# A change to a kernel

A Trainium2 kernel in Tile for eight cores. Each change is traced through the code before it is run; then its result is given, and at the end why.

## The inputs

From the reference program:

~~~python
kernel_name = 'mk_vit_tower_d1_tok_img1024_r4_a7ff59'
~~~

The reference program's inputs, by name, type and shape, before any split over the cores:

~~~text
x: bfloat16 [64, 3, 64, 64]
L0_tok_W1: bfloat16 [768, 256]
L0_tok_b1: bfloat16 [256]
L0_tok_W2: bfloat16 [256, 256]
L0_tok_b2: bfloat16 [256]
L0_attn_B_w: bfloat16 [64, 256]
L0_attn_C_w: bfloat16 [256, 64]
L0_attn_gate_w: bfloat16 [256, 256]
L0_attn_gate_b: bfloat16 [256]
L0_attn_log_decay: bfloat16 [256]
L0_ffn_rW1: bfloat16 [256, 512]
L0_ffn_rb1: bfloat16 [512]
L0_ffn_rW2: bfloat16 [512, 4]
L0_ffn_rb2: bfloat16 [4]
L0_ffn_We1: bfloat16 [4, 256, 1024]
L0_ffn_be1: bfloat16 [4, 1024]
L0_ffn_We2: bfloat16 [4, 1024, 256]
L0_ffn_be2: bfloat16 [4, 256]
~~~

## The kernel

This version passes the check below.

~~~python
import math
from contextlib import ExitStack
import concourse.bass as bass
import concourse.tile as tile
from concourse import mybir
from concourse.libnrt import (
    PhysicalAddress,
    get_dma_mask_from_physical,
    logical_to_physical_core_id,
)
from concourse.masks import make_identity
BF = mybir.dt.bfloat16
F32 = mybir.dt.float32
FR = mybir.dt.float32r
ALU = mybir.AluOpType
ACT = mybir.ActivationFunctionType
ET = mybir.EngineType
AX = mybir.AxisListType
P = 128
E = 4
EPS = 1e-5
def input_shard_spec() -> dict[str, tuple]:
    return {"x": (("core_a", "core_b", "hbm"), None, None, None)}
def kernel(tc: tile.TileContext, ins: dict, outs: list) -> None:
    nc = tc.nc
    out = outs[0]
    with (
        tc.tile_pool(name="w", bufs=1) as wp,
        tc.tile_pool(name="a", bufs=1) as ap,
        tc.tile_pool(name="ps", bufs=1, space=bass.MemoryType.PSUM) as pp,
        tc.manual_schedule(engines={ET.PE, ET.Activation, ET.DVE, ET.Pool, ET.SP}),
        ExitStack() as stack,
    ):
        gath = wp.tile([P, 7, 256], BF, name="gath")
        def open_cc():
            return stack.enter_context(
                tc.collective(replica_groups=[list(range(8))], shared_outs=[gath[:]], sems=1)
            )
        res, cc = _compute(nc, wp, ap, pp, ins, gath, open_cc)
        (recv,) = cc.sems
        rows = out[:, :, :].rearrange("b l d -> (b l) d")
        nc.sync.dma_start(out=rows[0:128, :], in_=res[:])
        for arm in tc.SwitchCoreId([ET.Pool], n=128):
            rank = arm.logical % 8
            root = PhysicalAddress.from_phys(
                logical_to_physical_core_id(arm.logical - rank, arm.node_id_4, trn_type="TRN2")
            )
            if rank == 0:
                total = 0
                for r in range(1, 8):
                    src = logical_to_physical_core_id(arm.logical + r, arm.node_id_4, trn_type="TRN2")
                    total += bin(get_dma_mask_from_physical(src, int(arm) % 128)).count("1")
                cc.wait_entry_barrier(synchronizes=[gath[:]])
                cc.wait_inc(recv, total, acquire=[gath[:]])
            else:
                dst_phys = logical_to_physical_core_id(arm.logical - rank, arm.node_id_4, trn_type="TRN2")
                cc.remote_dma(
                    gath[:, rank - 1, :],
                    res[:],
                    remote_sem=recv,
                    pid=root.pnc,
                    routing_id=root.rid,
                    dma_engine_mask=get_dma_mask_from_physical(int(arm) % 128, dst_phys),
                )
        nc.sync.dma_start(out=rows[128:1024, :].rearrange("(r p) d -> p r d", p=P), in_=gath[:])
def _compute(nc, wp, ap, pp, ins, gath, open_cc):
    x = ins["x"]
    W1, b1, W2, b2 = (ins["L0_tok_" + k] for k in ("W1", "b1", "W2", "b2"))
    Bw, Cw, gw = ins["L0_attn_B_w"], ins["L0_attn_C_w"], ins["L0_attn_gate_w"]
    gb, ld = ins["L0_attn_gate_b"], ins["L0_attn_log_decay"]
    rW1, rb1, rW2, rb2 = (ins["L0_ffn_" + k] for k in ("rW1", "rb1", "rW2", "rb2"))
    We1, be1, We2, be2 = (ins["L0_ffn_" + k] for k in ("We1", "be1", "We2", "be2"))
    pe, dve, act, pool, sp = nc.tensor, nc.vector, nc.scalar, nc.gpsimd, nc.sync
    wz = wp.tile([P, P], BF, name="wz")
    dve.memset(wz[:], 0.0)
    ones = wp.tile([P, P], BF, name="ones")
    dve.memset(ones[:], 1.0)
    be1r = wp.tile([P, P], BF, name="be1r")
    dve.memset(be1r[:], 0.0)
    warm = ap.tile([1, 1], F32, name="warm")
    act.activation(out=warm[:], in_=ones[0:1, 0:1], func=ACT.Silu)
    rw2c = wp.tile([P, 16], BF, name="rw2c")
    rb1c = wp.tile([P, 4], BF, name="rb1c")
    be2r = wp.tile([P, 256], BF, name="be2r")
    act.copy(out=be2r[:], in_=wz[:, 0:1].to_broadcast([P, 256]))
    b2r = wp.tile([P, 257], FR, name="b2r")
    act.copy(out=b2r[:], in_=wz[:, 0:1].to_broadcast([P, 257]))
    onesr = wp.tile([P, P], FR, name="onesr")
    act.copy(out=onesr[:], in_=ones[:])
    identf = wp.tile([P, P], F32, name="identf")
    make_identity(nc, identf[:])
    xv = x[:, :, :, :].flatten().rearrange("(p h f) -> h p f", p=96, h=2)
    xs = [wp.tile([96, 512], BF, name=f"xs{ph}") for ph in range(2)]
    for ph in range(2):
        sp.dma_start(out=xs[ph][:], in_=xv[ph])
    w1s = [wp.tile([P, 3, 256], BF, name=f"w1s{ph}") for ph in range(2)]
    W1v = W1[:, :].rearrange("(c ph p) d -> ph p c d", ph=2, p=P)
    sp.dma_start(out=w1s[0][:], in_=W1v[0])
    sp.dma_start(out=w1s[1][:], in_=W1v[1])
    w2s = wp.tile([P, 2, 256], BF, name="w2s")
    sp.dma_start(out=w2s[:], in_=W2[:, :].rearrange("(k p) d -> p k d", p=P))
    b2s = wp.tile([1, 256], BF, name="b2s")
    pool.dma_start(out=b2s[:], in_=b2[:].unsqueeze(0))
    ldc = wp.tile([P, 2], BF, name="ldc")
    pool.dma_start(out=ldc[:], in_=ld[:].rearrange("(c p) -> p c", p=P))
    b1c = wp.tile([P, 2], BF, name="b1c")
    pool.dma_start(out=b1c[:], in_=b1[:].rearrange("(c p) -> p c", p=P))
    pool.dma_start(out=be1r[0:32, :], in_=be1[:, :].rearrange("e (k p) -> (e k) p", p=P))
    pool.dma_start(out=rb1c[:], in_=rb1[:].rearrange("(n i) -> n i", i=4))
    cs = wp.tile([P, 2, 64], BF, name="cs")
    sp.dma_start(out=cs[:], in_=Cw[:, :].rearrange("(k p) s -> p k s", p=P))
    gws = wp.tile([P, 2, 256], BF, name="gws")
    sp.dma_start(out=gws[:], in_=gw[:, :].rearrange("(k p) d -> p k d", p=P))
    bs = wp.tile([P, 256], BF, name="bs")
    sp.dma_start(out=bs[:], in_=Bw[:, :].unsqueeze(0).to_broadcast([2, 64, 256]))
    gbb = wp.tile([P, 256], BF, name="gbb")
    rw1s = wp.tile([P, 2, 512], BF, name="rw1s")
    sp.dma_start(out=rw1s[:], in_=rW1[:, :].rearrange("(k p) d -> p k d", p=P))
    sp.dma_start(out=gbb[:], in_=gb[:].partition_broadcast(P))
    sp.dma_start(out=rw2c[:], in_=rW2[:, :].rearrange("(n i) e -> n (i e)", i=4))
    rb2b = wp.tile([P, 4], BF, name="rb2b")
    we1s = [wp.tile([P, 2, 1024], BF, name=f"we1_{e}") for e in range(E)]
    we2s = [wp.tile([P, 8, 256], BF, name=f"we2_{e}") for e in range(E)]
    def load_e(t, src, e):
        sp.dma_start(out=t[e][:], in_=src[e].rearrange("(k p) d -> p k d", p=P))
    load_e(we1s, We1, 0)
    sp.dma_start(out=rb2b[:], in_=rb2[:].partition_broadcast(P))
    sp.dma_start(out=be2r[0:4, :], in_=be2[:, :])
    for e in range(1, E):
        load_e(we1s, We1, e)
        load_e(we2s, We2, e - 1)
    load_e(we2s, We2, 3)
    ltf = wp.tile([P, P], F32, name="ltf")
    pool.memset(ltf[:], 0.5)
    pool.affine_select(
        out=ltf[:], in_=ltf[:], compare_op=ALU.is_gt, fill=0.0, base=0,
        pattern=[[1, P]], channel_multiplier=-1,
    )
    pool.affine_select(
        out=ltf[:], in_=ltf[:], compare_op=ALU.is_ge, fill=0.0, base=0,
        pattern=[[-16, 8], [0, 16]], channel_multiplier=1,
    )
    ebase = wp.tile([P, 4], F32, name="ebase")
    pool.memset(ebase[:], math.e)
    mhalf = wp.tile([P, 1], F32, name="mhalf")
    pool.memset(mhalf[:], -0.5)
    lgp = ap.tile([P, 8], F32, name="lgp")
    pool.memset(lgp[:], -3.0e38)
    pw = ap.tile([P, 2, 16], F32, name="pw")
    pool.memset(pw[:], 1.0)
    ident = wp.tile([P, P], BF, name="ident")
    dve.tensor_copy(out=ident[:], in_=identf[:])
    identr = wp.tile([P, P], FR, name="identr")
    ct = ap.tile([P, 256], BF, name="ct")
    dve.memset(ct[:], 0.0)
    dve.memset(gath[:], 0.0)
    def bank(tag, shape, name, dt=F32):
        return pp.tile(shape, dt, tag=tag, bufs=1, name=name)
    def spin(n, cols=128, tag="c1"):
        wps = bank(tag, [P, 512], "wps")
        for _ in range(n):
            pe.matmul(wps[:, 0:cols], lhsT=wz[:, 0:128], rhs=wz[:, 0:cols], start=True, stop=True)
    spin(20)
    xq = ap.tile([96, 2, 4, P], BF, name="xq")
    xT = ap.tile([P, 2, 4, 96], BF, name="xT")
    for ph in range(2):
        for gh in range(2):
            g2 = slice(gh * 2, gh * 2 + 2)
            (act.copy if ph and gh else dve.tensor_copy)(
                out=xq[:, ph, g2].rearrange("r g (p q) -> r g p q", p=8),
                in_=xs[ph][:].rearrange("r (p g q) -> r g p q", p=8, g=4)[:, g2],
            )
    for ph in range(2):
        for gh in range(2):
            xps = bank(("b0", "b1", "a2", "a3")[ph * 2 + gh], [P, 2, 96], "xps", BF)
            for g in range(2):
                pe.transpose(xps[:, g, :], xq[:, ph, gh * 2 + g, :], ident[:96, :96])
            dve.tensor_copy(out=xT[:, ph, gh * 2 : gh * 2 + 2], in_=xps[:])
    xTv = xT[:].rearrange("p h g (b c y) -> p h c b y g", c=3, y=4)
    h = bank("c0", [P, 258], "h")
    act.activation(out=h[:, 0:1], in_=wz[:, 0:1], func=ACT.Copy, bias=math.sqrt(256.0 * EPS))
    bm = ap.tile([1, 1], F32, name="bm")
    bj = ap.tile([1, 256], F32, name="bj")
    act.activation(out=bj[:], in_=b2s[:], func=ACT.Copy, scale=-1.0 / 256, accum_out=bm[:])
    act.activation(out=b2r[0:1, 0:256], in_=b2s[:], func=ACT.Identity, bias=bm[:])
    act.copy(out=b2r[0:1, 256:257], in_=bm[:])
    dve.tensor_scalar(out=identr[:], in0=identf[:], scalar1=16.0, scalar2=None, op0=ALU.mult)
    cwT = ap.tile([P, P], BF, name="cwT")
    dve.memset(cwT[:], 0.0)
    th = ap.tile([P, 2], F32, name="th")
    act.activation(out=th[:], in_=ldc[:], func=ACT.Tanh, scale=0.5)
    wm = ap.tile([P, 2], F32, name="wm")
    wj = ap.tile([P, 2, 256], BF, name="wj")
    for k in range(2):
        dve.tensor_scalar(
            out=wj[:, k], in0=w2s[:, k, :], scalar1=-1.0 / 256, scalar2=0.0, op0=ALU.mult, op1=ALU.add,
            accum_out=wm[:, k : k + 1],
        )
    w2c = wp.tile([P, 2, 257], FR, name="w2c")
    for k in range(2):
        dve.tensor_scalar(
            out=w2c[:, k, 0:256], in0=w2s[:, k, :], scalar1=wm[:, k : k + 1], scalar2=None, op0=ALU.add
        )
    h1T = ap.tile([P, 2, P], FR, name="h1T")
    hps = [bank(f"a{m}", [P, P], f"hps{m}") for m in range(2)]
    for ph in range(2):
        for m in range(2):
            for c in range(3):
                pe.matmul(
                    hps[m][:], lhsT=w1s[ph][:, c, m * P : (m + 1) * P], rhs=xTv[:, ph, c],
                    start=(ph == 0 and c == 0), stop=(ph == 1 and c == 2),
                )
    for m in range(2):
        act.activation(out=h1T[:, m, :], in_=hps[m][:], func=ACT.Silu, bias=b1c[:, m : m + 1])
    hTp = [bank(f"b{m}", [P, P], f"hTp{m}") for m in range(2)]
    pe.matmul(h[:, 1:258], lhsT=onesr[:], rhs=b2r[:], start=True, stop=False)
    for m in range(2):
        pe.matmul(hTp[m][:], lhsT=b2r[:, m * P : (m + 1) * P], rhs=onesr[:], start=True, stop=False)
    cps = bank("a2", [P, P], "cps", BF)
    pe.transpose(cps[:], cs[:].rearrange("p k s -> p (k s)"), ident[:])
    for k in range(2):
        dve.tensor_copy(out=ct[k * 64 : k * 64 + 64, k * P : (k + 1) * P], in_=cps[k * 64 : k * 64 + 64, :])
    def gate_t(c):
        t = bank(("a3", "a0")[c], [P, 256], "gps", BF)
        for k in range(2):
            pe.transpose(t[:, k * P : (k + 1) * P], gws[:, k, c * P : (c + 1) * P], ident[:])
        return t
    mgg = [wp.tile([P, 256], FR, name=f"mgg{c}") for c in range(2)]
    mgb = [wp.tile([P, 256], FR, name=f"mgb{c}") for c in range(2)]
    for c in range(2):
        gps = gate_t(c)
        (act.copy if c else dve.tensor_copy)(out=mgg[c][:], in_=gps[:])
    dec = pw[:, :, 1:2]
    pool.tensor_scalar(out=dec, in0=th[:].unsqueeze(2), scalar1=0.5, scalar2=0.5, op0=ALU.mult, op1=ALU.add)
    pool.tensor_tensor(out=pw[:, :, 2:3], in0=dec, in1=dec, op=ALU.mult)
    pool.tensor_copy(out=w2c[:, :, 256:257], in_=wm[:].unsqueeze(2))
    for w in (2, 4, 8):
        n = min(2 * w, 15) - w
        pool.tensor_tensor(
            out=pw[:, :, w + 1 : w + 1 + n], in0=pw[:, :, 1 : 1 + n],
            in1=pw[:, :, w : w + 1].to_broadcast([P, 2, n]), op=ALU.mult,
        )
    pwt = ap.tile([P, 2, 8, 16], F32, name="pwt")
    pool.tensor_copy(out=pwt[:], in_=pw[:].unsqueeze(2).to_broadcast([P, 2, 8, 16]))
    for c in range(2):
        pe.matmul(h[:, 1:258], lhsT=h1T[:, c, :], rhs=w2c[:, c, :], start=False, stop=(c == 1))
    for m in range(2):
        for c in range(2):
            pe.matmul(
                hTp[m][:], lhsT=w2c[:, c, m * P : (m + 1) * P], rhs=h1T[:, c, :], start=False, stop=(c == 1),
            )
    ve1 = ap.tile([P, 1], F32, name="ve1")
    sqj = ap.tile([P, 258], F32, name="sqj")
    act.activation(
        out=sqj[:, 0:257], in_=h[:, 0:257], func=ACT.Square, scale=1.0 / 16, accum_out=ve1[:]
    )
    hT = ap.tile([P, 2, P], FR, name="hT")
    dve.tensor_copy(out=hT[:, 0], in_=hTp[0][:])
    act.copy(out=hT[:, 1], in_=hTp[1][:])
    mps = [bank(f"a{q + 1}", [P, 256], f"mps{q}") for q in range(2)]
    for q in (0, 1):
        pe.matmul(mps[q][:], lhsT=bs[:, q * P : (q + 1) * P], rhs=ct[:], start=True, stop=True)
    dve.tensor_copy(out=mgb[0][:], in_=mps[0][:])
    act.copy(out=mgb[1][:], in_=mps[1][:])
    rs1 = ap.tile([P, 1], F32, name="rs1")
    pool.tensor_tensor(out=rs1[:], in0=ve1[:], in1=mhalf[:], op=ALU.pow)
    lt = wp.tile([P, P], FR, name="lt")
    rw1r = wp.tile([P, 2, 512], FR, name="rw1r")
    pool.tensor_copy(out=rw1r[:], in_=rw1s[:])
    rb1f = wp.tile([P, 512], FR, name="rb1f")
    rb1b = wp.tile([P, 4, P], BF, name="rb1b")
    rw2b = wp.tile([P, 16, P], BF, name="rw2b")
    def bcast(i, tag):
        t = bank(tag, [P, 8, P], "rw2p", BF)
        for j in range(8):
            pe.transpose(t[:, j], rw2c[:, i * 8 + j : i * 8 + j + 1].to_broadcast([P, P]), ident[:])
        return t
    aps = bank("c1", [P, 256], "aps")
    for c in range(2):
        pe.transpose(aps[:, c * P : (c + 1) * P], pwt[:, c].rearrange("p b l -> p (b l)"), identf[:])
    atab = ap.tile([P, 256], F32, name="atab")
    act.copy(out=atab[:], in_=aps[:])
    act.activation(out=lt[:], in_=ltf[:], func=ACT.Copy, scale=rs1[:])
    bgg = bank("a3", [P, 256], "bgg")
    for c in range(2):
        pe.matmul(bgg[:], lhsT=hT[:, c, :], rhs=mgg[c][:], start=(c == 0), stop=(c == 1))
    bgb = bank("a0", [P, 256], "bgb")
    for c in range(2):
        pe.matmul(bgb[:], lhsT=hT[:, c, :], rhs=mgb[c][:], start=(c == 0), stop=(c == 1))
    hb = ap.tile([P, 257], F32, name="hb")
    act.copy(out=hb[:], in_=h[:, 1:258])
    hmean = hb[:, 256:257]
    bep = bank("b1", [P, P], "bep", BF)
    pe.transpose(bep[:], be1r[:], ident[:])
    be1c = wp.tile([P, 32], BF, name="be1c")
    act.copy(out=be1c[:], in_=bep[:, 0:32])
    rbp = bank("b0", [P, 4, P], "rbp", BF)
    for i in range(4):
        pe.transpose(rbp[:, i], rb1c[:, i : i + 1].to_broadcast([P, P]), ident[:])
    bc0 = bcast(0, "c1")
    v = ap.tile([P, 256], FR, name="v")
    gl = ap.tile([P, 256], F32, name="gl")
    seen = ap.tile([P, 4], F32, name="seen")
    dve.tensor_copy(out=seen[:, 0:1], in_=gbb[:, 0:1])
    dve.tensor_copy(out=seen[:, 1:2], in_=rs1[:])
    dve.scalar_tensor_tensor(
        out=gl[:], in0=bgg[:], scalar=rs1[:], in1=gbb[:], op0=ALU.mult, op1=ALU.add
    )
    halves = [slice(0, P), slice(P, 256)]
    for q in halves:
        dve.tensor_tensor(out=v[:, q], in0=bgb[:, q], in1=atab[:, q], op=ALU.mult)
    dve.tensor_copy(out=rb1b[:], in_=rbp[:])
    cc = open_cc()
    pool.tensor_copy(out=rb1f[:].rearrange("p (n i) -> p i n", i=4), in_=rb1b[:])
    gate = ap.tile([P, 256], F32, name="gate")
    act.activation(out=gate[:], in_=gl[:], func=ACT.Tanh, scale=0.5)
    act.activation(out=warm[:], in_=ones[0:1, 0:1], func=ACT.Gelu)
    hsp = [bank(t, [P, P], "hsp") for t in ("b1", "a0")]
    for i, q in enumerate(halves):
        pe.matmul(hsp[i][:], lhsT=lt[:], rhs=v[:, q], start=True, stop=True)
    dve.tensor_copy(out=seen[:, 2:3], in_=gate[:, 0:1])
    y = ap.tile([P, 256], F32, name="y")
    s2 = ap.tile([P, 2], F32, name="s2")
    for i, q in enumerate(halves):
        dve.scalar_tensor_tensor(
            out=y[:, q], in0=gate[:, q], scalar=1.0, in1=hsp[i][:], op0=ALU.add, op1=ALU.mult,
            accum_out=s2[:, i : i + 1],
        )
    h2x = ap.tile([P, 257], F32, name="h2x")
    h2 = h2x[:, 0:256]
    dve.tensor_tensor(out=h2[:, halves[0]], in0=y[:, halves[0]], in1=hb[:, halves[0]], op=ALU.add)
    negm = ap.tile([P, 1], F32, name="negm")
    dve.tensor_scalar(
        out=negm[:], in0=s2[:, 0:1], scalar1=s2[:, 1:2], scalar2=-1.0 / 256, op0=ALU.add, op1=ALU.mult
    )
    dve.tensor_tensor(out=h2[:, halves[1]], in0=y[:, halves[1]], in1=hb[:, halves[1]], op=ALU.add)
    def sel(k, c0, n):
        return ident[:k, c0 : c0 + n].unsqueeze(2).to_broadcast([k, n, P])
    lps = {}
    for i, tag in enumerate(("a1", "a2", "a3", "a0")):
        lp = bank(tag, [P, 4, P], "lp")
        pe.matmul(lp[:], lhsT=be1r[:], rhs=sel(P, i * 4, 4), start=True, stop=False)
        lps[i] = lp
    bc2 = bank("b0", [P, 8, P], "rw2p", BF)
    def bcast2(js):
        for j in js:
            pe.transpose(bc2[:, j], rw2c[:, 8 + j : 9 + j].to_broadcast([P, P]), ident[:])
    bcast2(range(4))
    x2u = [bank(t, [P, P], "x2u") for t in ("b1", "c0")]
    ve2 = ap.tile([P, 1], F32, name="ve2")
    act.activation(out=h2x[:, 256:257], in_=negm[:], func=ACT.Copy, scale=-1.0, bias=math.sqrt(256.0 * EPS))
    act.activation(out=sqj[:, 0:257], in_=h2x[:], func=ACT.Square, bias=negm[:], accum_out=ve2[:])
    act.copy(out=rw2b[:, 0:8], in_=bc0[:])
    h2c = ap.tile([P, 256], FR, name="h2c")
    for q in halves:
        dve.tensor_scalar(out=h2c[:, q], in0=h2[:, q], scalar1=negm[:], scalar2=None, op0=ALU.add)
    rs2 = ap.tile([P, 1], F32, name="rs2")
    pool.tensor_tensor(out=rs2[:], in0=ve2[:], in1=mhalf[:], op=ALU.pow)
    for c in range(2):
        pe.matmul(x2u[c][:], lhsT=h2c[:, c * P : (c + 1) * P], rhs=identr[:], start=True, stop=True)
    bcast2(range(4, 8))
    x2r = ap.tile([P, 2, P], FR, name="x2r")
    dve.tensor_copy(out=x2r[:, 0], in_=x2u[0][:])
    dve.tensor_copy(out=x2r[:, 1], in_=x2u[1][:])
    act.copy(out=rw2b[:, 8:12], in_=bc2[:, 0:4])
    dg = ap.tile([P, P], FR, name="dg")
    dve.tensor_scalar(out=dg[:], in0=identr[:], scalar1=rs2[:], scalar2=None, op0=ALU.mult)
    dgs = ap.tile([P, P], FR, name="dgs")
    dve.tensor_scalar(
        out=dgs[:], in0=identf[:], scalar1=rs2[:], scalar2=ve2[:], op0=ALU.mult, op1=ALU.mult
    )
    rhp = bank("b1", [P, 512], "rhp")
    pe.matmul(rhp[:], lhsT=x2r[:, 0, :], rhs=rw1r[:, 0, :], start=True, stop=False)
    pe.matmul(rhp[:], lhsT=x2r[:, 1, :], rhs=rw1r[:, 1, :], start=False, stop=False)
    x2p = [bank(t, [P, P], "x2p") for t in ("c1", "c0")]
    for c in range(2):
        pe.matmul(x2p[c][:], lhsT=h2c[:, c * P : (c + 1) * P], rhs=dg[:], start=True, stop=True)
    x2b = ap.tile([P, 2, P], BF, name="x2b")
    dve.tensor_copy(out=x2b[:, 0], in_=x2p[0][:])
    act.copy(out=x2b[:, 1], in_=x2p[1][:])
    dve.tensor_copy(out=rw2b[:, 12:16], in_=bc2[:, 4:8])
    pe.matmul(rhp[:], lhsT=dgs[:], rhs=rb1f[:], start=False, stop=True)
    h2m = ap.tile([P, 256], F32, name="h2m")
    dve.tensor_scalar(out=h2m[:], in0=h2, scalar1=hmean, scalar2=None, op0=ALU.subtract)
    hTe = {}
    def l1(e, b, between=None):
        lp = lps.pop(e * 2 + b)
        for j, c in [(i // 2, i % 2) for i in range(8)] if e + b else [(i % 4, i // 4) for i in range(8)]:
            col = (b * 4 + j) * P
            if between is not None and j == 2 and c == 0:
                between()
            pe.matmul(
                lp[:, j, :], lhsT=we1s[e][:, c, col : col + P], rhs=x2b[:, c, :],
                start=False, stop=(j == 3 and c == 1), skip_group_check=(e >= 2),
            )
        if b == 0:
            t = ap.tile([P, 8, P], BF, tag="hTe", bufs=2, name="hTe")
            hTe[e] = t
        act.activation(out=hTe[e][:, b * 4 : b * 4 + 4, :], in_=lp[:], func=ACT.Gelu)
    def preload(i):
        lp = bank(("a1", "a2", "a3", "a0")[i % 4], [P, 4, P], "lp")
        act.copy(out=lp[:], in_=be1c[:, i * 4 : i * 4 + 4].unsqueeze(2).to_broadcast([P, 4, P]))
        lps[i] = lp
    def l2(e, tag, lo=0, hi=256, between=None):
        yo = bank(tag, [P, hi - lo], "yo")
        for j in range(8):
            if j == 3 and between is not None:
                between()
            pe.matmul(yo[:], lhsT=hTe[e][:, j, :], rhs=we2s[e][:, j, lo:hi], start=(j == 0), stop=(j == 7))
        return yo
    rh = ap.tile([P, 512], F32, name="rh")
    act.activation(out=rh[:], in_=rhp[:], func=ACT.Gelu, scale=rs2[:])
    l1(0, 0)
    l1(0, 1)
    preload(4)
    l1(1, 0)
    preload(5)
    l1(1, 1)
    preload(6)
    preload(7)
    yo0 = l2(0, "b0")
    lgq = ap.tile([P, 4], F32, name="lgq")
    lgj = [ap.tile([P, 4, P], F32, name=f"lgj{e}") for e in range(E)]
    rw2v = rw2b[:].rearrange("p (i e) n -> p e i n", e=4)
    rhv = rh[:].rearrange("p (n i) -> p i n", i=4)
    for e in range(E):
        dve.scalar_tensor_tensor(
            out=lgj[e][:], in0=rhv, scalar=1.0, in1=rw2v[:, e], op0=ALU.mult, op1=ALU.mult,
            accum_out=lgq[:, e : e + 1],
        )
    dve.tensor_tensor(out=lgp[:, 0:4], in0=lgq[:], in1=rb2b[:], op=ALU.add)
    top = ap.tile([P, 8], F32, name="top")
    dve.max(out=top[:], in_=lgp[:])
    dl = ap.tile([P, 4], F32, name="dl")
    dve.tensor_scalar(out=dl[:], in0=lgp[:, 0:4], scalar1=top[:, 0:1], scalar2=None, op0=ALU.subtract)
    ex = ap.tile([P, 4], F32, name="ex")
    pool.tensor_tensor(out=ex[:], in0=ebase[:], in1=dl[:], op=ALU.pow)
    ssum = ap.tile([P, 1], F32, name="ssum")
    dve.tensor_reduce(out=ssum[:], in_=ex[:], axis=AX.X, op=ALU.add)
    rsum = ap.tile([P, 1], F32, name="rsum")
    dve.reciprocal(out=rsum[:], in_=ssum[:])
    cw0 = ap.tile([P, 4], F32, name="cw0")
    dve.scalar_tensor_tensor(
        out=cw0[:], in0=lgp[:, 0:4], scalar=top[:, 1:2], in1=ex[:], op0=ALU.is_ge, op1=ALU.mult
    )
    cw = ap.tile([P, 4], F32, name="cw")
    dve.tensor_scalar(out=cw[:], in0=cw0[:], scalar1=rsum[:], scalar2=None, op0=ALU.mult)
    res = ap.tile([P, 256], BF, name="res")
    def accum(yo, e, prev, out_t, lo=0, hi=256):
        dve.scalar_tensor_tensor(
            out=out_t, in0=yo[:], scalar=cw[:, e : e + 1], in1=prev[:, lo:hi], op0=ALU.mult, op1=ALU.add
        )
    acc = [ap.tile([P, 256], F32, name=f"acc{i}") for i in range(4)]
    l1(2, 0)
    l1(2, 1)
    yo1 = l2(1, "b1")
    l1(3, 0)
    cwp = bank("a1", [4, P], "cwp")
    l1(3, 1, lambda: pe.transpose(cwp[:], cw[:], identf[:]))
    accum(yo0, 0, h2m, acc[0][:])
    dve.tensor_copy(out=cwT[0:4, :], in_=cwp[:])
    accum(yo1, 1, acc[0], acc[1][:])
    bp = bank("a2", [P, 256], "bp")
    yo2 = l2(2, "c0", between=lambda: pe.matmul(bp[:], lhsT=cwT[:], rhs=be2r[:], start=True, stop=True))
    dve.tensor_tensor(out=acc[2][:], in0=bp[:], in1=acc[1][:], op=ALU.add)
    accum(yo2, 2, acc[2], acc[3][:])
    yo3 = l2(3, "b0", 0, 192)
    accum(yo3, 3, acc[3], res[:, 0:192], 0, 192)
    yo4 = l2(3, "c1", 192, 256)
    accum(yo4, 3, acc[3], res[:, 192:256], 192, 256)
    return res, cc
~~~

## The check

Each version is built for the chip and then run in the instruction-level simulator with its race detector on. The run must end, and the outputs must be finite and agree with the reference within bounds. A version can fail by a data race, a semaphore race, a deadlock, NaN or inf, wrong values, a read of memory that it has not written, or a refusal by the build. The simulator fills memory that was never written with NaN and refuses most reads of bytes that still belong to an earlier tile. Tile gives a tile its slot at its first write; tiles of one tag take their slots in the order in which the code first writes them, while other ready work may be reordered; a deadlock over slots is found when the kernel is built.

## Change 1, to the kernel above

~~~diff
--- before.py
+++ after.py
@@ -129,17 +129,9 @@
     for e in range(1, E):
         load_e(we1s, We1, e)
         load_e(we2s, We2, e - 1)
-    load_e(we2s, We2, 3)
-    ltf = wp.tile([P, P], F32, name="ltf")
-    pool.memset(ltf[:], 0.5)
-    pool.affine_select(
-        out=ltf[:], in_=ltf[:], compare_op=ALU.is_gt, fill=0.0, base=0,
-        pattern=[[1, P]], channel_multiplier=-1,
-    )
-    pool.affine_select(
-        out=ltf[:], in_=ltf[:], compare_op=ALU.is_ge, fill=0.0, base=0,
-        pattern=[[-16, 8], [0, 16]], channel_multiplier=1,
-    )
+    last = We2[E - 1].rearrange("(k p) d -> p k d", p=P)
+    for j in (0, 4):
+        sp.dma_start(out=we2s[E - 1][:, j : j + 4], in_=last[:, j : j + 4])
     ebase = wp.tile([P, 4], F32, name="ebase")
     pool.memset(ebase[:], math.e)
     mhalf = wp.tile([P, 1], F32, name="mhalf")
@@ -263,23 +255,35 @@
     dve.tensor_copy(out=mgb[0][:], in_=mps[0][:])
     act.copy(out=mgb[1][:], in_=mps[1][:])
     rs1 = ap.tile([P, 1], F32, name="rs1")
+    ltf = wp.tile([P, P], F32, name="ltf")
+    pool.memset(ltf[:], 0.5)
+    pool.affine_select(
+        out=ltf[:], in_=ltf[:], compare_op=ALU.is_gt, fill=0.0, base=0,
+        pattern=[[1, P]], channel_multiplier=-1,
+    )
+    pool.affine_select(
+        out=ltf[:], in_=ltf[:], compare_op=ALU.is_ge, fill=0.0, base=0,
+        pattern=[[-16, 8], [0, 16]], channel_multiplier=1,
+    )
     pool.tensor_tensor(out=rs1[:], in0=ve1[:], in1=mhalf[:], op=ALU.pow)
     lt = wp.tile([P, P], FR, name="lt")
     rw1r = wp.tile([P, 2, 512], FR, name="rw1r")
-    pool.tensor_copy(out=rw1r[:], in_=rw1s[:])
-    rb1f = wp.tile([P, 512], FR, name="rb1f")
+    for k in range(2):
+        pool.tensor_copy(
+            out=rw1r[:, k].rearrange("p (i n) -> p i n", i=4), in_=rw1s[:, k].rearrange("p (n i) -> p i n", i=4)
+        )
     rb1b = wp.tile([P, 4, P], BF, name="rb1b")
     rw2b = wp.tile([P, 16, P], BF, name="rw2b")
-    def bcast(i, tag):
-        t = bank(tag, [P, 8, P], "rw2p", BF)
-        for j in range(8):
+    def bcast(t, i, js):
+        for j in js:
             pe.transpose(t[:, j], rw2c[:, i * 8 + j : i * 8 + j + 1].to_broadcast([P, P]), ident[:])
-        return t
     aps = bank("c1", [P, 256], "aps")
     for c in range(2):
         pe.transpose(aps[:, c * P : (c + 1) * P], pwt[:, c].rearrange("p b l -> p (b l)"), identf[:])
     atab = ap.tile([P, 256], F32, name="atab")
     act.copy(out=atab[:], in_=aps[:])
+    hb = ap.tile([P, 257], F32, name="hb")
+    act.copy(out=hb[:], in_=h[:, 1:258])
     act.activation(out=lt[:], in_=ltf[:], func=ACT.Copy, scale=rs1[:])
     bgg = bank("a3", [P, 256], "bgg")
     for c in range(2):
@@ -287,17 +291,15 @@
     bgb = bank("a0", [P, 256], "bgb")
     for c in range(2):
         pe.matmul(bgb[:], lhsT=hT[:, c, :], rhs=mgb[c][:], start=(c == 0), stop=(c == 1))
-    hb = ap.tile([P, 257], F32, name="hb")
-    act.copy(out=hb[:], in_=h[:, 1:258])
     hmean = hb[:, 256:257]
     bep = bank("b1", [P, P], "bep", BF)
     pe.transpose(bep[:], be1r[:], ident[:])
     be1c = wp.tile([P, 32], BF, name="be1c")
-    act.copy(out=be1c[:], in_=bep[:, 0:32])
     rbp = bank("b0", [P, 4, P], "rbp", BF)
     for i in range(4):
         pe.transpose(rbp[:, i], rb1c[:, i : i + 1].to_broadcast([P, P]), ident[:])
-    bc0 = bcast(0, "c1")
+    bc0 = bank("c1", [P, 8, P], "rw2p", BF)
+    bcast(bc0, 0, range(5))
     v = ap.tile([P, 256], FR, name="v")
     gl = ap.tile([P, 256], F32, name="gl")
     seen = ap.tile([P, 4], F32, name="seen")
@@ -311,13 +313,14 @@
         dve.tensor_tensor(out=v[:, q], in0=bgb[:, q], in1=atab[:, q], op=ALU.mult)
     dve.tensor_copy(out=rb1b[:], in_=rbp[:])
     cc = open_cc()
-    pool.tensor_copy(out=rb1f[:].rearrange("p (n i) -> p i n", i=4), in_=rb1b[:])
     gate = ap.tile([P, 256], F32, name="gate")
     act.activation(out=gate[:], in_=gl[:], func=ACT.Tanh, scale=0.5)
-    act.activation(out=warm[:], in_=ones[0:1, 0:1], func=ACT.Gelu)
+    act.copy(out=be1c[:], in_=bep[:, 0:32])
+    act.copy(out=rw2b[:, 0:8], in_=bc0[:])
     hsp = [bank(t, [P, P], "hsp") for t in ("b1", "a0")]
     for i, q in enumerate(halves):
         pe.matmul(hsp[i][:], lhsT=lt[:], rhs=v[:, q], start=True, stop=True)
+    bcast(bc0, 0, range(5, 8))
     dve.tensor_copy(out=seen[:, 2:3], in_=gate[:, 0:1])
     y = ap.tile([P, 256], F32, name="y")
     s2 = ap.tile([P, 2], F32, name="s2")
@@ -330,8 +333,11 @@
     h2 = h2x[:, 0:256]
     dve.tensor_tensor(out=h2[:, halves[0]], in0=y[:, halves[0]], in1=hb[:, halves[0]], op=ALU.add)
     negm = ap.tile([P, 1], F32, name="negm")
-    dve.tensor_scalar(
+    pool.tensor_scalar(
         out=negm[:], in0=s2[:, 0:1], scalar1=s2[:, 1:2], scalar2=-1.0 / 256, op0=ALU.add, op1=ALU.mult
+    )
+    pool.tensor_scalar(
+        out=h2x[:, 256:257], in0=negm[:], scalar1=-1.0, scalar2=math.sqrt(256.0 * EPS), op0=ALU.mult, op1=ALU.add
     )
     dve.tensor_tensor(out=h2[:, halves[1]], in0=y[:, halves[1]], in1=hb[:, halves[1]], op=ALU.add)
     def sel(k, c0, n):
@@ -342,44 +348,39 @@
         pe.matmul(lp[:], lhsT=be1r[:], rhs=sel(P, i * 4, 4), start=True, stop=False)
         lps[i] = lp
     bc2 = bank("b0", [P, 8, P], "rw2p", BF)
-    def bcast2(js):
-        for j in js:
-            pe.transpose(bc2[:, j], rw2c[:, 8 + j : 9 + j].to_broadcast([P, P]), ident[:])
-    bcast2(range(4))
+    bcast(bc2, 1, range(4))
     x2u = [bank(t, [P, P], "x2u") for t in ("b1", "c0")]
     ve2 = ap.tile([P, 1], F32, name="ve2")
-    act.activation(out=h2x[:, 256:257], in_=negm[:], func=ACT.Copy, scale=-1.0, bias=math.sqrt(256.0 * EPS))
     act.activation(out=sqj[:, 0:257], in_=h2x[:], func=ACT.Square, bias=negm[:], accum_out=ve2[:])
-    act.copy(out=rw2b[:, 0:8], in_=bc0[:])
+    act.activation(out=warm[:], in_=ones[0:1, 0:1], func=ACT.Gelu)
     h2c = ap.tile([P, 256], FR, name="h2c")
     for q in halves:
         dve.tensor_scalar(out=h2c[:, q], in0=h2[:, q], scalar1=negm[:], scalar2=None, op0=ALU.add)
     rs2 = ap.tile([P, 1], F32, name="rs2")
     pool.tensor_tensor(out=rs2[:], in0=ve2[:], in1=mhalf[:], op=ALU.pow)
     for c in range(2):
-        pe.matmul(x2u[c][:], lhsT=h2c[:, c * P : (c + 1) * P], rhs=identr[:], start=True, stop=True)
-    bcast2(range(4, 8))
+        pe.matmul(x2u[c][:], lhsT=h2c[:, halves[c]], rhs=identr[:], start=True, stop=True)
+    bcast(bc2, 1, range(4, 8))
     x2r = ap.tile([P, 2, P], FR, name="x2r")
-    dve.tensor_copy(out=x2r[:, 0], in_=x2u[0][:])
-    dve.tensor_copy(out=x2r[:, 1], in_=x2u[1][:])
-    act.copy(out=rw2b[:, 8:12], in_=bc2[:, 0:4])
-    dg = ap.tile([P, P], FR, name="dg")
-    dve.tensor_scalar(out=dg[:], in0=identr[:], scalar1=rs2[:], scalar2=None, op0=ALU.mult)
-    dgs = ap.tile([P, P], FR, name="dgs")
-    dve.tensor_scalar(
-        out=dgs[:], in0=identf[:], scalar1=rs2[:], scalar2=ve2[:], op0=ALU.mult, op1=ALU.mult
-    )
+    for c in range(2):
+        dve.tensor_copy(out=x2r[:, c], in_=x2u[c][:])
+    x2s = ap.tile([P, 256], BF, name="x2s")
+    x2b = ap.tile([P, 2, P], BF, name="x2b")
+    x2p = [bank(t, [P, P], "x2p", BF) for t in ("c0", "c1")]
     rhp = bank("b1", [P, 512], "rhp")
     pe.matmul(rhp[:], lhsT=x2r[:, 0, :], rhs=rw1r[:, 0, :], start=True, stop=False)
-    pe.matmul(rhp[:], lhsT=x2r[:, 1, :], rhs=rw1r[:, 1, :], start=False, stop=False)
-    x2p = [bank(t, [P, P], "x2p") for t in ("c1", "c0")]
-    for c in range(2):
-        pe.matmul(x2p[c][:], lhsT=h2c[:, c * P : (c + 1) * P], rhs=dg[:], start=True, stop=True)
-    x2b = ap.tile([P, 2, P], BF, name="x2b")
-    dve.tensor_copy(out=x2b[:, 0], in_=x2p[0][:])
-    act.copy(out=x2b[:, 1], in_=x2p[1][:])
-    dve.tensor_copy(out=rw2b[:, 12:16], in_=bc2[:, 4:8])
-    pe.matmul(rhp[:], lhsT=dgs[:], rhs=rb1f[:], start=False, stop=True)
+    for c, q in enumerate(halves):
+        dve.tensor_scalar(out=x2s[:, q], in0=h2c[:, q], scalar1=rs2[:], scalar2=16.0, op0=ALU.mult, op1=ALU.mult)
+        pe.transpose(x2p[c][:], x2s[:, q], ident[:])
+    for c in range(2):
+        dve.tensor_copy(out=x2b[:, c], in_=x2p[c][:])
+    pe.matmul(rhp[:], lhsT=x2r[:, 1, :], rhs=rw1r[:, 1, :], start=False, stop=True)
+    act.copy(out=rw2b[:, 8:16], in_=bc2[:])
+    rhb = ap.tile([P, 512], F32, name="rhb")
+    dve.scalar_tensor_tensor(
+        out=rhb[:], in0=rhp[:], scalar=rs2[:], in1=rb1b[:].rearrange("p i n -> p (i n)"),
+        op0=ALU.mult, op1=ALU.add,
+    )
     h2m = ap.tile([P, 256], F32, name="h2m")
     dve.tensor_scalar(out=h2m[:], in0=h2, scalar1=hmean, scalar2=None, op0=ALU.subtract)
     hTe = {}
@@ -404,13 +405,13 @@
     def l2(e, tag, lo=0, hi=256, between=None):
         yo = bank(tag, [P, hi - lo], "yo")
         for j in range(8):
-            if j == 3 and between is not None:
-                between()
+            if between is not None:
+                between(j)
             pe.matmul(yo[:], lhsT=hTe[e][:, j, :], rhs=we2s[e][:, j, lo:hi], start=(j == 0), stop=(j == 7))
         return yo
     rh = ap.tile([P, 512], F32, name="rh")
-    act.activation(out=rh[:], in_=rhp[:], func=ACT.Gelu, scale=rs2[:])
     l1(0, 0)
+    act.activation(out=rh[:], in_=rhb[:], func=ACT.Gelu)
     l1(0, 1)
     preload(4)
     l1(1, 0)
@@ -422,7 +423,7 @@
     lgq = ap.tile([P, 4], F32, name="lgq")
     lgj = [ap.tile([P, 4, P], F32, name=f"lgj{e}") for e in range(E)]
     rw2v = rw2b[:].rearrange("p (i e) n -> p e i n", e=4)
-    rhv = rh[:].rearrange("p (n i) -> p i n", i=4)
+    rhv = rh[:].rearrange("p (i n) -> p i n", i=4)
     for e in range(E):
         dve.scalar_tensor_tensor(
             out=lgj[e][:], in0=rhv, scalar=1.0, in1=rw2v[:, e], op0=ALU.mult, op1=ALU.mult,
@@ -455,13 +456,18 @@
     l1(2, 1)
     yo1 = l2(1, "b1")
     l1(3, 0)
+    l1(3, 1)
     cwp = bank("a1", [4, P], "cwp")
-    l1(3, 1, lambda: pe.transpose(cwp[:], cw[:], identf[:]))
     accum(yo0, 0, h2m, acc[0][:])
     dve.tensor_copy(out=cwT[0:4, :], in_=cwp[:])
     accum(yo1, 1, acc[0], acc[1][:])
     bp = bank("a2", [P, 256], "bp")
-    yo2 = l2(2, "c0", between=lambda: pe.matmul(bp[:], lhsT=cwT[:], rhs=be2r[:], start=True, stop=True))
+    def cw_t(j):
+        if j == 2:
+            pe.transpose(cwp[:], cw[:], identf[:])
+        if j == 7:
+            pe.matmul(bp[:], lhsT=cwT[:], rhs=be2r[:], start=True, stop=True)
+    yo2 = l2(2, "c0", between=cw_t)
     dve.tensor_tensor(out=acc[2][:], in0=bp[:], in1=acc[1][:], op=ALU.add)
     accum(yo2, 2, acc[2], acc[3][:])
     yo3 = l2(3, "b0", 0, 192)
~~~

### Trace

1. Hunks in order.
 - `we2s[3]` arrives in two DMAs over `j:j+4` for j = 0, 4.
 - `ltf` build moves after `mgb`.
 - `rw1r` is filled permuted to (i n); `rb1f` goes.
 - `bcast` takes a tile and an index range; `hb` copy moves up.
 - `be1c` copy moves after the gate Tanh; `bc0` (tag c1) is filled by `range(5)`, then later by `range(5, 8)`; the `rw2b[:, 0:8]` copy moves between them.
 - `negm` and `h2x[:, 256:257]` go to Pool.
 - `dg`, `dgs` are replaced by `x2s`, BF `x2p` on c0, c1, and `rhb`.
 - `l2` calls `between(j)` at each j.
 - `rh` Gelu follows `l1(0, 0)`; `rhv` becomes (i n).
 - `cwp` (tag a1) is transposed inside `l2(2, ...)` through `cw_t`.

2. `we2s[3]`: the tile is [P, 8, 256]; slices 0:4 and 4:8 cover all 8 rows of the k axis. `last` has shape (128, 8, 256), sliced the same way. Complete before `l2(3, ...)`.

3. `ltf`: who writes it before `act.activation(out=lt[:], in_=ltf[:], ...)`? The memset and both `affine_select` calls now sit on Pool ahead of the `rs1` pow, and `lt` comes later in the code. All three act on SBUF, so Pool's lack of PSUM does not matter.

4. Router permutation: is the hidden order consistent? `rw1r[:, k]` viewed (i n) takes `rw1s` column n*4+i. `rbp[:, i]` makes `rb1b[:, i, n]` equal to rb1[n*4+i], and it is flattened as (i n). `rhp` comes out in (i n), `rhb` adds like to like, and `rhv` reads `p (i n) -> p i n`. `rw2v` is [p, e, i, n], from index i*4+e. All agree.

5. Router scale: formerly the bias matmul added rs2*ve2*rb1, and the Gelu scale rs2 made it rs2²*ve2 = 1 times rb1, as rs2 = ve2^-0.5. Now `rhb` = rhp*rs2 + rb1b directly. `x2r` still carries 16 through `identr`. Equal in value. `x2s` = h2c*rs2*16 equals the old `h2c` times `dg`, followed by a plain transpose in BF. `rhb` has one PSUM input and one SBUF input, so the single-PSUM-input limit stated in the Trainium skill's PSUM page holds.

6. Pool's `negm`: operands `s2` columns and `negm` are SBUF. The last column is -negm + c; the Square's bias adds negm, leaving c, as before.

7. `bc0`, followed in code order. `bc0 = bank("c1", [P, 8, P], "rw2p", BF)` is 8*128*2 = 2048 bytes, the whole bank. `bcast(bc0, 0, range(5))` writes j = 0, 1, ..., 4, bytes 0 to 1279 of each partition. Next comes `act.copy(out=rw2b[:, 0:8], in_=bc0[:])`, reading bytes 0 to 2047. Only after that, past the `hsp` matmuls, does `bcast(bc0, 0, range(5, 8))` write bytes 1280 to 2047.

8. Could the copy be made to wait for j = 5, 6, 7? Dependencies come from the tile access history as instructions are issued. When the copy is traced, the only writes to `bc0` are j = 0..4, so those are its RAW edges. The later transposes become writes after a read and wait for the copy. The order is thus fixed the wrong way round: neither a race nor a cycle.

9. What lies in bytes 1280 to 2047 of bank c1? Earlier c1 tiles: `wps`, written only in columns 0:128 fp32, bytes 0 to 511; `aps`, 256 fp32, bytes 0 to 1023. There are eight tags of one bank each, so no other tag shares this bank. Nothing has written those bytes: the read meets memory never written, on every schedule. `rw2b[:, 5:8]` would then carry NaN into `lgj`, `lgq` and the logits, with no later line rewriting `rw2b[:, 0:8]`.

10. `bc2`: `range(4)`, then `range(4, 8)`, then `act.copy(out=rw2b[:, 8:16], in_=bc2[:])`. All eight are written before the read here.

11. `cwp`: formerly `l1(3, 1, ...)` transposed into it before the DVE copy. Now `l1(3, 1)` has no callback; `cwp = bank("a1", [4, P], "cwp")` is followed by `dve.tensor_copy(out=cwT[0:4, :], in_=cwp[:])`, and the first write to `cwp` is at j == 2 of `l2(2, "c0", between=cw_t)`, later in the code. So this copy reads a tile with no write at all, hence no slot yet. At j == 7, `bp` then uses a `cwT` made from that read. How the builder treats a read of a tile without a slot is not in the printed lines. If it goes through, the bytes are the stale `lp` of a1.

12. Remaining PSUM reuse. `be1c` copy of `bep` (b1) precedes the `hsp[0]` matmul in code, so b1's reuse waits for it. `x2p` on c0 waits for the `x2r` copy of `x2u[1]`; c1 waits for the `rw2b` copy and the last `bcast`. PE, ACT and DVE order here shows no cycle.

13. Weighing: two reads precede their writes. Step 9's is certain in any order and step 11's reads a tile before its first write. Both are uninitialised or stale reads; the NaN in the logits would only be the consequence, and a build refusal over `cwp` is a lesser possibility. The forecast is that the version fails by reading memory that was not written.

Verdict before the run: it reads memory that it has not written, or goes out of bounds (chance of passing: 3 in 100).

### Result

The version read memory that it had not written, or went out of bounds.

~~~text
concourse.bass_interp.WorkerFailure: Worker process crashed during simulation: 1 (exit code 1), 2 (exit code 1), 3 (exit code 1), 4 (exit code 1), 5 (exit code 1), 6 (exit code 1), 7 (exit code 1), 8 (exit code 1)
Worker 1 raised RuntimeError: Attempt to read data for psum tensor rw2p_350 (id: 21) accessed memory that's partially uninitialized
(The other workers' errors are in this exception's `raised`, and on stderr.)
~~~

## Trying a fix

Steps 7 to 9 found it: psum tensor `rw2p_350` matches `bc0`, partially uninitialized when `rw2b[:, 0:8]` is copied. The copy must follow `range(5, 8)`, leaving `hsp` first on PE. Step 11's `cwT` copy has the same slip; it belongs between `cw_t`'s transpose and `bp`.

~~~diff
--- before.py
+++ after.py
@@ -317,9 +317,9 @@
     act.activation(out=gate[:], in_=gl[:], func=ACT.Tanh, scale=0.5)
     act.copy(out=be1c[:], in_=bep[:, 0:32])
-    act.copy(out=rw2b[:, 0:8], in_=bc0[:])
     hsp = [bank(t, [P, P], "hsp") for t in ("b1", "a0")]
     for i, q in enumerate(halves):
         pe.matmul(hsp[i][:], lhsT=lt[:], rhs=v[:, q], start=True, stop=True)
     bcast(bc0, 0, range(5, 8))
+    act.copy(out=rw2b[:, 0:8], in_=bc0[:])
     dve.tensor_copy(out=seen[:, 2:3], in_=gate[:, 0:1])
     y = ap.tile([P, 256], F32, name="y")
@@ -460,5 +460,4 @@
     cwp = bank("a1", [4, P], "cwp")
     accum(yo0, 0, h2m, acc[0][:])
-    dve.tensor_copy(out=cwT[0:4, :], in_=cwp[:])
     accum(yo1, 1, acc[0], acc[1][:])
     bp = bank("a2", [P, 256], "bp")
@@ -466,4 +465,5 @@
         if j == 2:
             pe.transpose(cwp[:], cw[:], identf[:])
+            dve.tensor_copy(out=cwT[0:4, :], in_=cwp[:])
         if j == 7:
             pe.matmul(bp[:], lhsT=cwT[:], rhs=be2r[:], start=True, stop=True)
~~~

All eight slices of `bc0` are now written before its only read, and `cwT` is filled after the transpose and before `bp` reads it. The `be1c` copy on ACT still precedes the `hsp` matmuls in the code, so b1 is freed without a cycle; `accum(yo1, ...)` does not need `cwT`. No tile is added. The remaining risk is a fault in the rewritten router or LayerNorm path that the first stop hid, which the values traced make unlikely. Chance of passing: 88 in 100.

The patched version was refused by the build.

~~~text
(Matmult: I-271)Source Kernel "test_kernel:timed_kernel"File "kernel.py",line 208 [INTERNAL_ERROR] [NCC_IXCG864] ISA check failed - Please open a support ticket at https:/issues/new. You may also be able to obtain more information using the 'XLA_IR_DEBUG' and 'XLA_HLO_DEBUG' environment variables.
~~~

### A second try, on top of the first

The first fault is gone, and the build now shows another that it hid. The message names a `Matmult`, `I-271`, at line 208 and an ISA check, without the rule. Counted from `import math`, line 208 is `pe.matmul(h[:, 1:258], lhsT=onesr[:], rhs=b2r[:], ...)`. It streams 257 `FR` columns to an output one fp32 element into its bank; an odd count and an odd start are likely what the check refuses, though change 1 leaves that line alone. The matmul over `w2c[:, c, :]` has the same shape and, for c = 1, starts at byte 1028. A repair has to give both an even count and start. Moving the constant column into `b2r` at 256, with the mean at 257, does so in one matmul.

~~~diff
--- before.py
+++ after.py
@@ -84,6 +84,6 @@
     be2r = wp.tile([P, 256], BF, name="be2r")
     act.copy(out=be2r[:], in_=wz[:, 0:1].to_broadcast([P, 256]))
-    b2r = wp.tile([P, 257], FR, name="b2r")
-    act.copy(out=b2r[:], in_=wz[:, 0:1].to_broadcast([P, 257]))
+    b2r = wp.tile([P, 258], FR, name="b2r")
+    act.copy(out=b2r[:], in_=wz[:, 0:1].to_broadcast([P, 258]))
     onesr = wp.tile([P, P], FR, name="onesr")
     act.copy(out=onesr[:], in_=ones[:])
@@ -171,10 +171,10 @@
     xTv = xT[:].rearrange("p h g (b c y) -> p h c b y g", c=3, y=4)
     h = bank("c0", [P, 258], "h")
-    act.activation(out=h[:, 0:1], in_=wz[:, 0:1], func=ACT.Copy, bias=math.sqrt(256.0 * EPS))
+    act.activation(out=b2r[0:1, 256:257], in_=wz[0:1, 0:1], func=ACT.Copy, bias=math.sqrt(256.0 * EPS))
     bm = ap.tile([1, 1], F32, name="bm")
     bj = ap.tile([1, 256], F32, name="bj")
     act.activation(out=bj[:], in_=b2s[:], func=ACT.Copy, scale=-1.0 / 256, accum_out=bm[:])
     act.activation(out=b2r[0:1, 0:256], in_=b2s[:], func=ACT.Identity, bias=bm[:])
-    act.copy(out=b2r[0:1, 256:257], in_=bm[:])
+    act.copy(out=b2r[0:1, 257:258], in_=bm[:])
     dve.tensor_scalar(out=identr[:], in0=identf[:], scalar1=16.0, scalar2=None, op0=ALU.mult)
     cwT = ap.tile([P, P], BF, name="cwT")
@@ -189,5 +189,5 @@
             accum_out=wm[:, k : k + 1],
         )
-    w2c = wp.tile([P, 2, 257], FR, name="w2c")
+    w2c = wp.tile([P, 2, 258], FR, name="w2c")
     for k in range(2):
         dve.tensor_scalar(
@@ -206,5 +206,5 @@
         act.activation(out=h1T[:, m, :], in_=hps[m][:], func=ACT.Silu, bias=b1c[:, m : m + 1])
     hTp = [bank(f"b{m}", [P, P], f"hTp{m}") for m in range(2)]
-    pe.matmul(h[:, 1:258], lhsT=onesr[:], rhs=b2r[:], start=True, stop=False)
+    pe.matmul(h[:], lhsT=onesr[:], rhs=b2r[:], start=True, stop=False)
     for m in range(2):
         pe.matmul(hTp[m][:], lhsT=b2r[:, m * P : (m + 1) * P], rhs=onesr[:], start=True, stop=False)
@@ -226,5 +226,6 @@
     pool.tensor_scalar(out=dec, in0=th[:].unsqueeze(2), scalar1=0.5, scalar2=0.5, op0=ALU.mult, op1=ALU.add)
     pool.tensor_tensor(out=pw[:, :, 2:3], in0=dec, in1=dec, op=ALU.mult)
-    pool.tensor_copy(out=w2c[:, :, 256:257], in_=wm[:].unsqueeze(2))
+    pool.tensor_copy(out=w2c[:, :, 256:257], in_=wz[:, 0:2].unsqueeze(2))
+    pool.tensor_copy(out=w2c[:, :, 257:258], in_=wm[:].unsqueeze(2))
     for w in (2, 4, 8):
         n = min(2 * w, 15) - w
@@ -236,5 +237,5 @@
     pool.tensor_copy(out=pwt[:], in_=pw[:].unsqueeze(2).to_broadcast([P, 2, 8, 16]))
     for c in range(2):
-        pe.matmul(h[:, 1:258], lhsT=h1T[:, c, :], rhs=w2c[:, c, :], start=False, stop=(c == 1))
+        pe.matmul(h[:], lhsT=h1T[:, c, :], rhs=w2c[:, c, :], start=False, stop=(c == 1))
     for m in range(2):
         for c in range(2):
@@ -283,6 +284,6 @@
     atab = ap.tile([P, 256], F32, name="atab")
     act.copy(out=atab[:], in_=aps[:])
-    hb = ap.tile([P, 257], F32, name="hb")
-    act.copy(out=hb[:], in_=h[:, 1:258])
+    hb = ap.tile([P, 258], F32, name="hb")
+    act.copy(out=hb[:], in_=h[:])
     act.activation(out=lt[:], in_=ltf[:], func=ACT.Copy, scale=rs1[:])
     bgg = bank("a3", [P, 256], "bgg")
@@ -292,5 +293,5 @@
     for c in range(2):
         pe.matmul(bgb[:], lhsT=hT[:, c, :], rhs=mgb[c][:], start=(c == 0), stop=(c == 1))
-    hmean = hb[:, 256:257]
+    hmean = hb[:, 257:258]
     bep = bank("b1", [P, P], "bep", BF)
     pe.transpose(bep[:], be1r[:], ident[:])
~~~

Both matmuls into `h` now stream 258 columns from its first element, and each row of `w2c` takes 1032 bytes. Row 0 of `b2r` carries the constant to every partition and the zero column of `w2c` leaves it unchanged, so Square still sums 256 data columns and the constant. Rounding it to `FR` should be harmless. The main risk is the inferred rule: the base kernel passed with 257 columns, so the check may have refused something else. Chance of passing: 57 in 100.

The patched version passed the check.

The run confirms the patch as a whole in the check; it was not run on a chip. Both early reads are cured by order: the `rw2b[:, 0:8]` copy gives up its early place, and the `cwT` copy now comes after `accum(yo1, ...)` on DVE. The second try guessed the refused rule. "A repair has to give both an even count and start" is not shown: no run separated the two, and the unchanged kernel passed with 257 columns starting at `h[:, 1:258]`. That the first fault hid this refusal is unproven too, and the order that the check states, first the build and then the simulator, speaks against it.

## Why change 1 failed

The rule that decides the first fault is in the code and the check's terms: for most reads, this `act.copy` of `bc0` among them, every slice that is read must be written earlier in the program. Before the change, `bcast(0, "c1")` filled all eight slices above their copy, and `l1(3, 1, ...)` transposed into `cwp` above its copy.

A chip would be harmed by the early `bc0` read too: the Trainium skill's PSUM page says that data persists from earlier kernels of the same process and that a fresh process reads 0.0, so `rw2b[:, 5:8]` would take leftovers or zeros and could spoil the router logits (not run).

For the refusal by the build, the runs bear out less. It went away once both accumulating matmuls into `h` covered 258 columns from its first element. Neither the rule behind it nor the reason why the kernel before the change escaped it is shown, so no line of the change can be named as its trigger.

The trace in hindsight. The forecast was right, by the real cause. Steps 7 to 9 decided it, and they hold.

Step 11 left open how the builder treats the read of `cwp` before any write. The run of change 1 reached the simulator, so that read did not stop it before then. What the simulator would say of it was not seen, because the first try mended both reads at once. Step 9's NaN in the logits was not reached.

The trace did not raise the layout of `h`, which change 1 leaves alone. The patched version keeps the split fill of `bc0` and the transpose of `cwp` inside `l2(2, ...)`, and passes with the constant and the mean moved to columns 256 and 257.

To carry over. When a change splits a tile's fill into parts or moves its fill into a later callback, check that every slice a consumer reads is written above that consumer in the code, because a write traced later only waits for the read.
